# A change to a kernel

A Trainium2 kernel in Tile. Each change is traced through the code before it is run; then its result is given, and at the end why.

## The inputs

From the reference program:

~~~python
kernel_name = 'mk_sandwich_d1_jaxref_r8_143cb6'
~~~

The reference program's inputs, by name, type and shape:

~~~text
L0_attn_u: float32 [4, 1024, 256]
L0_attn_in_proj_kernel: float32 [256, 1288]
L0_attn_conv1d_weight: float32 [768, 4]
L0_attn_conv1d_bias: float32 [768]
L0_attn_dt_bias: float32 [8]
L0_attn_A_log: float32 [8]
L0_attn_D: float32 [8]
L0_attn_norm_weight: float32 [512]
L0_attn_out_proj_kernel: float32 [512, 256]
L0_ffn_gate_W_packed: int32 [2048, 128]
L0_ffn_gate_scales: float32 [2048, 8]
L0_ffn_up_W_packed: int32 [2048, 128]
L0_ffn_up_scales: float32 [2048, 8]
L0_ffn_down_W_packed: int32 [256, 1024]
L0_ffn_down_scales: float32 [256, 64]
~~~

## The kernel

This version passes the check below. Parts that the changes do not touch are left out, as marked.

~~~python
import math
from contextlib import ExitStack
import concourse.bass as bass
import concourse.tile as tile
from concourse import mybir
from concourse._compat import with_exitstack
F32 = mybir.dt.float32
I32 = mybir.dt.int32
U8 = mybir.dt.uint8
F8 = mybir.dt.float8e4
AF = mybir.ActivationFunctionType
ALU = mybir.AluOpType
PSUM = bass.MemoryType.PSUM
P = 128
EPS = 1e-5
NB, L, DM = 4, 1024, 256
DI, NH, HD, DS = 512, 8, 64, 128
DPROJ = 2 * DI + 2 * DS + NH
NF = (DI + 2 * DS) // P
SEGS = [(0, 0, 256), (0, 256, 256)] + [(b, 0, 512) for b in range(1, NB)] + \
    [(b, 512, 512) for b in range(NB)]
TMAX = 512
CMAX = TMAX // P
HALF = TMAX // 2
EARLY = 60000.0
FRONT = 2 + 1 + NF
MASKED = -1.0e30
MLP = 2048
NN = MLP // P
C0, C1 = 0.7978845608028654, 0.044715
class View:
    def __init__(self, buf, chain=()):
        self.buf, self.chain = buf, chain
    def __getitem__(self, at):
        return View(self.buf, self.chain + (lambda a: a[at],))
    def rearrange(self, *p, **k):
        return View(self.buf, self.chain + (lambda a: a.rearrange(*p, **k),))
    def bitcast(self, *p):
        return View(self.buf, self.chain + (lambda a: a.bitcast(*p),))
    def unsqueeze(self, *p):
        return View(self.buf, self.chain + (lambda a: a.unsqueeze(*p),))
    def to_broadcast(self, *p):
        return View(self.buf, self.chain + (lambda a: a.to_broadcast(*p),))
    def partition_broadcast(self, *p):
        return View(self.buf, self.chain + (lambda a: a.partition_broadcast(*p),))
    def on(self, slot):
        a = slot
        for f in self.chain:
            a = f(a)
        return a
class Buffer:
    def __init__(self, pool, kind):
        self.pool, self.slot, self.left, self.product = pool, None, 0, None
        self.kind = kind
        self.touched = []
class Pool:
    def __init__(self, slots, ahead=1):
        self.slots, self.ahead = slots, ahead
        self.free = [(0.0, k) for k in range(len(slots))]
        self.waiting, self.full = [], set()
    def get(self, kind=None):
        b = Buffer(self, kind)
        self.waiting.append(b)
        return View(b)
    def may_start(self, b):
        if b.slot is not None:
            return 0.0
        if not self.free:
            return None
        at = 0
        while at < self.ahead and at < len(self.waiting) and self.waiting[at] is not b:
            at += 1
        if at >= self.ahead or at >= len(self.waiting) or (at > 0 and len(self.free) < 2):
            return None
        return min(self.free)[0]
    def take(self, b):
        when, b.slot = min(self.free)
        assert b.kind != "seeded" or b.slot in self.full
        (self.full.add if b.kind else self.full.discard)(b.slot)
        self.free.remove((when, b.slot))
        self.waiting.remove(b)
class Step:
    pass
SLACK = {"SP": 1500.0, **{(e, "PE"): 600.0 for e in ("DVE", "ACT", "POOL")},
# ... lines 85 to 103 left out
class Recorder:
    ENGINES = {"tensor": "PE", "vector": "DVE", "scalar": "ACT", "gpsimd": "POOL", "sync": "SP"}
    def __init__(self, nc):
        self.nc, self.steps, self.key, self.floor = nc, [], None, 0.0
    def __getattr__(self, engine):
        if engine not in self.ENGINES:
            raise AttributeError(engine)
        return Queue(self, engine)
    def add(self, engine, name, args, kwargs):
        st = Step()
        st.engine, st.name, st.args, st.kwargs = engine, name, args, kwargs
        st.at, st.key, st.floor = len(self.steps), self.key, self.floor
        outs, ins = [], []
# ... lines 117 to 119 left out
        for k, a in kwargs.items():
            if isinstance(a, View):
                (outs if k in ("out", "accum_out") else ins).append(a)
        if name == "matmul" and not kwargs.get("start", True):
            ins.append(outs[0])
        before = {}
        st.buffers = []
        for write, views in ((False, ins), (True, outs)):
            for v in views:
                b = v.buf
                if b not in st.buffers:
                    st.buffers.append(b)
                a = v.on(b.pool.slots[0])
                for lo, hi in spans(a):
                    for lo2, hi2, w2, s2 in b.touched:
                        if s2 is not st and lo < hi2 and lo2 < hi and (write or w2):
                            flows = w2 and not write
                            before[s2] = before.get(s2, False) or flows
                        elif a.space == bass.MemoryType.PSUM and s2.engine != engine:
                            before.setdefault(s2, False)
        for write, views in ((False, ins), (True, outs)):
            for v in views:
                for lo, hi in spans(v.on(v.buf.pool.slots[0])):
                    if write:
                        v.buf.touched = [t for t in v.buf.touched
                                         if not (lo <= t[0] and t[1] <= hi and t[3] is not st)]
                    v.buf.touched.append((lo, hi, write, st))
        if engine == "PE":
            if outs[0].buf.product is not None:
                before.setdefault(outs[0].buf.product, False)
            outs[0].buf.product = st
        for b in st.buffers:
            b.left += 1
        st.before = before
        st.shapes = [tuple(v.on(v.buf.pool.slots[0]).shape) for v in outs + ins]
        st.pointers = sum(isinstance(kwargs.get(k), View) for k in ("bias", "scale"))
        st.space = [v.on(v.buf.pool.slots[0]).space for v in ins]
        st.bytes = 4
        for d in st.shapes[0]:
            st.bytes *= d
        st.n = max([1] + [self.width(s) for s in st.shapes])
        st.busy, st.after = self.weigh(st)
        self.steps.append(st)
        return st
    @staticmethod
    def width(shape):
        n = 1
        for d in shape[1:]:
            n *= d
        return n
    @staticmethod
    def weigh(st):
        e, n = st.engine, st.n
        if e == "PE":
            cols = Recorder.width(st.shapes[0])
            if st.name == "transpose":
                return max(109.0, cols * 0.42), 220.0
            return 2 * max(109.0, cols * 0.837), 220.0
        if e == "DVE":
            if st.name == "bn_stats":
                return 60 + n * 1.05, 130.0
            if st.name == "tensor_scalar" and bass.MemoryType.PSUM not in st.space:
                return 70 + n * 0.53, 130.0
            return 65 + n * 1.05 + (0 if st.name == "tensor_tensor" else 20), 130.0
        if e == "ACT":
            if st.name == "dma_start":
                return 500.0, 0.0
            acc = 93 if "accum_out" in st.kwargs else 0
            return 110 + n * 0.72 + 75 * st.pointers + acc, 160.0
        if e == "POOL":
            if ALU.pow in st.args:
                return 523.0, 70.0
            if st.name == "affine_select":
                return 40 + n * 1.0, 70.0
            return (250 if n < 40 else 60 + n * 1.9), 70.0
        return 60.0, 0.0
    def issue(self, tc, rank, patience):
        steps = self.steps
        follows = [[] for _ in steps]
        for st in steps:
            st.missing = len(st.before)
            st.ready = st.floor
            st.rank = rank(st)
            for b in st.before:
                follows[b.at].append(st)
        open_ = {e: [] for e in self.ENGINES.values()}
        for st in steps:
            if not st.missing:
                open_[st.engine].append(st)
        free = {e: 0.0 for e in open_}
        wires = {}
        order = []
        while len(order) < len(steps):
            best = None
            for e, sts in open_.items():
                when = {}
                for st in sts:
                    starts = [b.pool.may_start(b) for b in st.buffers]
                    if None not in starts:
                        when[st] = max(starts + [st.ready, free[e]])
                if when:
                    first = min(when.values()) + patience(e, min(when.values()))
                    pick = min((st for st in when if when[st] <= first),
                               key=lambda st: (st.rank, st.at))
                    if best is None or when[pick] < best[0]:
                        best = when[pick], pick
            assert best is not None, "the buffers do not suffice"
            t, st = best
            e = st.engine
            st.start = t
            free[e] = t + st.busy
            st.end = free[e] + st.after
            if st.name == "dma_start":
                begin = max(free[e], wires.get(e, 0.0))
                wires[e] = begin + st.bytes / 250.0
                st.end = wires[e] + 1900.0
            for b in st.buffers:
                if b.slot is None:
                    b.pool.take(b)
                b.left -= 1
                b.until = max(getattr(b, "until", 0.0), st.end)
                if not b.left:
                    b.pool.free.append((b.until, b.slot))
            open_[e].remove(st)
            order.append(st)
            for f in follows[st.at]:
                flows = f.before[st]
                if e == "PE" and f.engine == "PE":
                    r = st.start
                elif f.engine != e:
                    r = st.end + SLACK.get(e, SLACK.get((e, f.engine), 0.0))
                elif flows:
                    r = st.end
                else:
                    r = st.start
                f.ready = max(f.ready, r)
                f.missing -= 1
                if not f.missing:
                    open_[f.engine].append(f)
        self.order = order
        with tc.manual_schedule():
            for st in order:
                real = lambda a: a.on(a.buf.pool.slots[a.buf.slot]) if isinstance(a, View) else a
                getattr(getattr(self.nc, st.queue), st.name)(
                    *[real(a) for a in st.args], **{k: real(a) for k, a in st.kwargs.items()})
class Queue:
    def __init__(self, rec, queue):
        self.rec, self.queue = rec, queue
    def __getattr__(self, name):
        def call(*args, **kwargs):
            st = self.rec.add(Recorder.ENGINES[self.queue], name, args, kwargs)
            st.queue = self.queue
            return st
        return call
def rank(st):
    kind, s = st.key
    if kind == "ffn":
        return 25 + 10 * s if st.engine == "PE" else 5
    if kind == "down":
        return 27 + 10 * s
    return {"load": 0, "small": 11, "mix": 10 + 10 * s if s < 2 else 10 * s - 10, "w": 14 + 10 * s, "z": 13}[kind]
@with_exitstack
def mamba_ffn_kernel(
    ctx: ExitStack,
    tc: tile.TileContext,
    u: bass.AP,
    w_in: bass.AP,
    conv_w: bass.AP,
    conv_b: bass.AP,
    dt_bias: bass.AP,
    a_log: bass.AP,
    d_skip: bass.AP,
    norm_w: bass.AP,
    w_out: bass.AP,
    g_pack: bass.AP,
    g_scale: bass.AP,
    u_pack: bass.AP,
    u_scale: bass.AP,
    d_pack: bass.AP,
    d_scale: bass.AP,
    out: bass.AP,
):
    r = Recorder(tc.nc)
    sb = ctx.enter_context(tc.tile_pool(name="sb", bufs=1))
    psum = ctx.enter_context(tc.tile_pool(name="psum", bufs=1, space=PSUM))
    hbm = ctx.enter_context(tc.tile_pool(name="hbm", bufs=1, space=bass.MemoryType.DRAM))
    def pool(name, shape, k=1, ahead=2, of=None, dtype=F32):
        of = of or sb
        return Pool([of.tile(shape, dtype, name=f"{name}{j}") for j in range(k)], ahead)
    def fixed(name, shape):
        return pool(name, shape).get()
    def given(ap):
        return Pool([ap]).get()
    u, w_in, conv_w, conv_b, dt_bias, a_log, d_skip, norm_w, w_out = map(
        given, (u, w_in, conv_w, conv_b, dt_bias, a_log, d_skip, norm_w, w_out))
    g_pack, g_scale, u_pack, u_scale, d_pack, d_scale, out = map(
        given, (g_pack, g_scale, u_pack, u_scale, d_pack, d_scale, out))
    banks_a = pool("a", [P, 512], 2, 3, psum)
    banks_f = pool("f", [P, 512], 4, 2, psum)
    banks_d = pool("d", [P, 512], 2, 2, psum)
    pools = {
        "x": pool("x", [P, CMAX, DM], 3), "xnT": pool("xnT", [P, 2, TMAX]),
        "xc": pool("xc", [P, NF, TMAX]), "xn": pool("xn", [P, DM], 2, 3), "th": pool("th", [P, TMAX], 3, 3),
        "sz": pool("sz", [P, DI], 3), "e": pool("e", [P, NH, P], 2), "xt": pool("xt", [P, DI], 2),
        "bt": pool("bt", [P, DS], 2), "xdt": pool("xdt", [P, NH, HD], 2),
        "xw": pool("xw", [P, NH, HD], 2), "y": pool("y", [P, NH, HD], 3),
        "yo": pool("yo", [P, NH, HD]), "yT": pool("yT", [P, DI], 2), "xf": pool("xf", [P, 2, P], 2),
        "xfT": pool("xfT", [P, 2, TMAX], 2), "act": pool("act", [P, HALF], 3, 3),
        "fo": pool("fo", [P, DM], 2), "cst": pool("cst", [CMAX * NH, P], 2),
        "rows": pool("rows", [CMAX * NH, P], 2, of=hbm), "dec": pool("dec", [P, 3 * CMAX * NH], 2),
        "edge": pool("edge", [P, NF, 3], 2), "part": pool("part", [P, NF, 3], 2),
        **{k + who: pool(k + who, shape, 4, 4) for who in "mf"
           for k, shape in (("mv", [P, CMAX, 2]), ("st", [P, 6]), ("rs", [P, CMAX]))},
        "one": pool("one", [P, 1], 24, 8),
        **{k: pool(k, [P, CMAX * NH], 2)
           for k in ("dtv", "dte", "dtz", "dtz2", "dt", "da", "ncs", "dtd")},
    }
    def get(tag):
        return pools[tag].get()
    def rows_of(s):
        b, t0, T = SEGS[s]
        return b * L + t0, T
    shared = {}
    def by_segment(s, tag, cut):
        if s > 1:
            return cut(get(tag), slice(0, SEGS[s][2]))
        if tag not in shared:
            shared[tag] = get(tag)
        return cut(shared[tag], slice(SEGS[s][1], SEGS[s][1] + SEGS[s][2]))
    xs = {}
    def load_x(s):
        r0, T = rows_of(s)
        x = by_segment(s, "x", lambda t, c: t[:, c.start // P : c.stop // P, :])
        r.floor = (0.0, 12000.0, 30000.0)[min(s, 2)]
        r.sync.dma_start(out=x, in_=u[r0 : r0 + T, :].rearrange("(i p) d -> p i d", p=P))
        r.floor = 0.0
        xs[s] = x
    win = fixed("win", [P, 2, DPROJ])
    def load_win(c0, c1, queue=r.sync):
        queue.dma_start(out=win[:, :, c0:c1],
                         in_=w_in[:, c0:c1].rearrange("(k p) m -> p k m", p=P))
    r.key = ("load", 0)
    load_x(0)
    load_win(2 * DI, DPROJ)
    load_win(DI, 2 * DI)
    small_loads = {}
    for name, shape, src in (("dtb", [P, NH], dt_bias), ("aneg", [P, NH], a_log),
                             ("cw", [P, NF, 4], conv_w), ("cb", [P, NF], conv_b),
                             ("dsk", [P, NH], d_skip), ("nw", [P, DI // P], norm_w)):
        t = small_loads[name] = fixed(name, shape)
        if name == "cw":
            src = src.rearrange("p (f k) -> p f k", k=4)
        elif name in ("dtb", "aneg", "dsk"):
            src = src[0].partition_broadcast(P)
        r.scalar.dma_start(out=t, in_=src)
    dtb, aneg, cw, cb, dsk, nw = [small_loads[k] for k in ("dtb", "aneg", "cw", "cb", "dsk", "nw")]
    ident = fixed("ident", [P, P])
    r.gpsimd.memset(ident, 0.0)
    r.gpsimd.affine_select(out=ident, in_=ident, compare_op=ALU.not_equal, fill=1.0, base=0,
                           pattern=[[-1, P]], channel_multiplier=1)
    mhalf = fixed("mhalf", [P, CMAX])
    r.gpsimd.memset(mhalf, -0.5)
    upper = fixed("upper", [P, P])
    r.gpsimd.memset(upper, 1.0)
    r.gpsimd.affine_select(out=upper, in_=upper, compare_op=ALU.is_ge, fill=0.0,
                           base=0, pattern=[[1, P]], channel_multiplier=-1)
    lower = fixed("lower", [P, P])
    r.gpsimd.memset(lower, 1.0)
    r.gpsimd.affine_select(out=lower, in_=lower, compare_op=ALU.is_gt, fill=0.0,
                           base=0, pattern=[[-1, P]], channel_multiplier=1)
    ones = fixed("ones", [P, P])
    r.gpsimd.memset(ones, 1.0)
    wo = fixed("wo", [P, DI // P, DM])
    wide = fixed("wide", [P, 4 * MLP])
    wg, wu = [wide[:, j * 2 * MLP : (j + 1) * 2 * MLP].rearrange("p (k n) -> p k n", k=2)
              for j in range(2)]
    nblk = 2 * 7 * HALF
    blocks = [wide[:, j * nblk : (j + 1) * nblk].rearrange("p (m b c) -> p m b c", m=2, b=7)
              for j in range(2)]
    xsum = wide[:, 2 * nblk : 2 * nblk + 4 * HALF].rearrange("p (k c) -> p k c", k=4)
    sums = fixed("sums", [P, 4, HALF])
    stock = pool("stock", [NN // 4, P, 2, 7, HALF], of=hbm).get()
    wd = fixed("wd", [P, 2, MLP])
    state = [fixed(f"state{b}", [P, DI]) for b in range(NB)]
    tails = [fixed(f"tail{b}", [P, NF, 3]) for b in range(NB)]
    big = [fixed(f"big{j}", [P, 2 * MLP]) for j in range(2)]
    def over_heads(v, n):
        return v.unsqueeze(2).to_broadcast([P, NH, n])
    def little(tag, n):
        return get(tag)[:, :n]
    def rstd_of(var, n, factor=1.0):
        v = get("rsm")[:, :n]
        r.gpsimd.tensor_scalar(v, var, factor, EPS * factor, ALU.mult, ALU.add)
        r.gpsimd.tensor_tensor(v, v, mhalf[:, :n], ALU.pow)
        return v
    def stats_of(rows, who="m"):
        n = len(rows)
        mv = get("mv" + who)[:, :n, :]
        for i, row in enumerate(rows):
            st = get("st" + who)
            r.vector.bn_stats(st, row)
            r.vector.bn_aggr(mv[:, i, :], st)
        return mv
    def prepare_small():
        r.scalar.activation(aneg, aneg, AF.Exp)
        r.vector.tensor_scalar_mul(aneg, aneg, -1.0)
        r.vector.tensor_scalar_mul(cw, cw, 0.5)
        r.vector.tensor_scalar_mul(cb, cb, 0.5)
    def prepare_z():
        load_win(0, DI, r.scalar)
        for kk in range(2):
            r.scalar.activation(win[:, kk, 0:DI], win[:, kk, 0:DI], AF.Copy, scale=0.5)
    def prepare_wo():
        r.scalar.dma_start(out=wo, in_=w_out.rearrange("(c p) m -> p c m", p=P))
        n = DI // P
        mean = fixed("mean", [P, n])
        for c in range(n):
            r.scalar.activation(wo[:, c, :], wo[:, c, :], AF.Identity, scale=nw[:, c : c + 1],
                                accum_out=mean[:, c : c + 1])
        r.gpsimd.tensor_scalar(mean, mean, 1.0 / DM, 0.0, ALU.mult, ALU.add)
        for c in range(n):
            r.gpsimd.tensor_tensor(wo[:, c, :], wo[:, c, :],
                                   mean[:, c : c + 1].to_broadcast([P, DM]), ALU.subtract)
    def unpack(pack, scale, room, dst, queues, own, spare=None):
        w, sc = room[:, :MLP].bitcast(I32), room[:, MLP:]
        queues[0].dma_start(out=w, in_=pack)
        queues[1].dma_start(out=sc, in_=scale.unsqueeze(1).to_broadcast([8, 16, MLP]))
        if spare is None:
            by, lo, hi = [get("th") for _ in range(3)]
        else:
            by, lo, hi = [spare[:, k * 512 : (k + 1) * 512] for k in range(3)]
        sg = get("yo").rearrange("p h c -> p (h c)").bitcast(I32)
        r.scalar.copy(by.bitcast(U8), w.bitcast(U8).rearrange("p (n k) -> p n k", k=4)[:, :, 0])
        by, lo, hi = by.bitcast(I32), lo.bitcast(I32), hi.bitcast(I32)
        r.vector.tensor_scalar(lo, by, 0x07070707, 2, ALU.bitwise_and, ALU.logical_shift_left)
        r.vector.tensor_scalar(sg, by, 4, 0x80808080 - (1 << 32),
                               ALU.logical_shift_left, ALU.bitwise_and)
        r.vector.tensor_tensor(lo, lo, sg, ALU.bitwise_or)
        r.vector.tensor_scalar(hi, by, 2, 0x1C1C1C1C, ALU.logical_shift_right, ALU.bitwise_and)
        r.vector.tensor_scalar(sg, by, 0x80808080 - (1 << 32), None, ALU.bitwise_and)
        r.vector.tensor_tensor(hi, hi, sg, ALU.bitwise_or)
        for q in range(4):
            cols = slice(q * 512, (q + 1) * 512)
            for par, codes in enumerate((lo, hi)):
                (r.vector if q < own else r.gpsimd).tensor_tensor(
                    dst[:, par, cols], codes.bitcast(F8)[:, cols], sc[:, cols], ALU.mult)
    def weight_sums():
        for m, w in enumerate((wg, wu)):
            for b, (kk, c0) in enumerate(((0, 0), (1, 0), (1, MLP // 2))):
                r.sync.dma_start(
                    out=stock[:, :, m, b, :].rearrange("k p c -> p k c"),
                    in_=w[:, kk, c0 : c0 + MLP // 2].rearrange("p (k c) -> p k c", c=HALF))
            for k in range(NN // 4):
                lo = slice(k * HALF, (k + 1) * HALF)
                hi = slice(MLP // 2 + k * HALF, MLP // 2 + (k + 1) * HALF)
                a11, a12, a21, a22 = w[:, 0, lo], w[:, 1, lo], w[:, 0, hi], w[:, 1, hi]
                t = sums
                r.gpsimd.tensor_tensor(t[:, 0, :], a21, a22, ALU.add)
                r.gpsimd.tensor_tensor(t[:, 1, :], t[:, 0, :], a11, ALU.subtract)
                r.gpsimd.tensor_tensor(t[:, 2, :], a11, a21, ALU.subtract)
                r.gpsimd.tensor_tensor(t[:, 3, :], a12, t[:, 1, :], ALU.subtract)
                r.sync.dma_start(out=stock[k, :, m, 3:7, :], in_=t)
    xfT = {}
    def mixer(s):
        b, t0, T = SEGS[s]
        NC = T // P
        W = NC * NH
        v_ = {}
        def ps_a():
            v_["n"] = v_.get("n", 0) + 1
            if s == 0:
                return banks_f.get()
            return (banks_d if s == 1 and v_["n"] % 2 else banks_a).get()
        def norm_in():
            x = v_["x"] = xs[s]
# ... lines 495 to 507 left out
        def step_sizes():
            xnT = v_["xnT"]
            pdt = ps_a()
            for i in range(NC):
                for kk in range(2):
                    r.tensor.matmul(pdt[:, i * NH : (i + 1) * NH],
                                     lhsT=xnT[:, kk, i * P : (i + 1) * P],
                                     rhs=win[:, kk, DPROJ - NH : DPROJ],
                                     start=(kk == 0), stop=(kk == 1))
            v = little("dtv", W)
            r.vector.tensor_tensor(v.rearrange("p (i h) -> p i h", h=NH),
                                    pdt[:, :W].rearrange("p (i h) -> p i h", h=NH),
                                    dtb.unsqueeze(1).to_broadcast([P, NC, NH]), ALU.add)
            e = little("dte", W)
            r.vector.scalar_tensor_tensor(e, v, -1.0, v, ALU.mult, ALU.max)
            r.scalar.activation(e, e, AF.Exp, scale=-1.0)
            z = little("dtz", W)
            r.vector.tensor_scalar(z, e, 2.0, None, ALU.add)
            r.vector.reciprocal(z, z)
            r.vector.tensor_tensor(z, z, e, ALU.mult)
            z2 = little("dtz2", W)
            r.vector.tensor_tensor(z2, z, z, ALU.mult)
            r.vector.tensor_scalar(e, z2, 1.0 / 17.0, None, ALU.mult)
            for k in (15, 13, 11, 9, 7, 5, 3):
                r.vector.scalar_tensor_tensor(e, e, 1.0 / k, z2, ALU.add, ALU.mult)
            r.vector.scalar_tensor_tensor(e, e, 1.0, z, ALU.add, ALU.mult)
            r.vector.tensor_scalar(e, e, 2.0, None, ALU.mult)
            dt = v_["dt"] = little("dt", W)
            r.vector.scalar_tensor_tensor(dt, v, 0.0, e, ALU.max, ALU.add)
            da = v_["da"] = little("da", W)
            r.vector.tensor_tensor(da.rearrange("p (i h) -> p i h", h=NH),
                                    dt.rearrange("p (i h) -> p i h", h=NH),
                                    aneg.unsqueeze(1).to_broadcast([P, NC, NH]), ALU.mult)
        def decays():
            dt, da = v_["dt"], v_["da"]
            pct = ps_a()
            r.tensor.matmul(pct[:W, :P], lhsT=da, rhs=upper, start=True, stop=True)
            cst = get("cst")[:W, :]
            r.scalar.copy(cst, pct[:W, :P])
            rows = v_["rows"] = get("rows")[:W, :]
            r.sync.dma_start(out=rows, in_=cst)
            pcs = ps_a()
            for j, m in enumerate((upper, lower, ones)):
                r.tensor.matmul(pcs[:, j * W : (j + 1) * W], lhsT=m, rhs=da,
                                 start=True, stop=True)
            dec = get("dec")[:, : 3 * W]
            r.scalar.activation(dec, pcs[:, : 3 * W], AF.Exp)
            dec = v_["dec"] = dec.rearrange("p (a w) -> p a w", a=3)
            ncs = v_["ncs"] = little("ncs", W)
            r.vector.tensor_scalar(ncs, pcs[:, :W], -1.0, None, ALU.mult)
            dtd = v_["dtd"] = little("dtd", W)
            r.vector.tensor_tensor(dtd, dt, dec[:, 1, :], ALU.mult)
        def carried():
# ... lines 561 to 566 left out
            for k in range(3):
                n = 3 - k
                to = part if k else edge
                r.gpsimd.tensor_tensor(to[:, :, :n], tail[:, :, k:],
                                        cw[:, :, k : k + 1].to_broadcast([P, NF, n]), ALU.mult)
                if k:
                    r.gpsimd.tensor_tensor(edge[:, :, :n], edge[:, :, :n], part[:, :, :n],
                                            ALU.add)
        def features(f):
            xnT, xc = v_["xnT"], v_["xc"]
            pp = ps_a()
            for kk in range(2):
                r.tensor.matmul(pp[:, :T], lhsT=win[:, kk, DI + f * P : DI + (f + 1) * P],
                                 rhs=xnT[:, kk, :], start=(kk == 0), stop=(kk == 1))
            h = xc[:, f, :]
            r.scalar.activation(h, pp[:, :T], AF.Identity, scale=cw[:, f, 3:4],
                                 bias=cb[:, f : f + 1])
            if t0 + T < L:
                r.scalar.copy(tails[b][:, f, :], pp[:, T - 3 : T])
            if t0 > 0:
                r.vector.tensor_tensor(h[:, 0:3], h[:, 0:3], v_["edge"][:, f, :], ALU.add)
# ... lines 588 to 591 left out
            th = get("th")[:, :T]
            r.scalar.activation(th, h, AF.Tanh)
            r.vector.scalar_tensor_tensor(h, th, 1.0, h, ALU.add, ALU.mult)
        def inner(i):
            if i == 0 and s + 1 < len(SEGS) and s + 1 not in xs:
                load_x(s + 1)
            xnT, xc = v_["xnT"], v_["xc"]
            tok = slice(i * P, (i + 1) * P)
            hs = slice(i * NH, (i + 1) * NH)
            last = t0 + T == L and i == NC - 1
            n = f"{s}_{i}"
            e_ = v_["e", i] = get("e")
            r.sync.dma_start(out=e_, in_=v_["rows"][hs, :].partition_broadcast(P))
            r.gpsimd.affine_select(out=e_, in_=e_, compare_op=ALU.is_ge, fill=MASKED, base=0,
                                    pattern=[[0, NH], [1, P]], channel_multiplier=-1)
            for h in range(NH):
                j = i * NH + h
                r.scalar.activation(e_[:, h, :], e_[:, h, :], AF.Exp,
                                     bias=v_["ncs"][:, j : j + 1])
            px = ps_a()
            for f in range(4):
                r.tensor.transpose(px[:, f * P : (f + 1) * P], xc[:, f, tok], ident)
            xt = get("xt")
            r.scalar.copy(xt, px)
            xt = xt.rearrange("p (h c) -> p h c", c=HD)
            xdt = v_["xdt", i] = get("xdt")
            r.vector.tensor_tensor(xdt, xt, over_heads(v_["dt"][:, hs], HD), ALU.mult)
            if not last:
                xw = v_["xw", i] = get("xw")
                r.vector.tensor_tensor(xw, xt, over_heads(v_["dtd"][:, hs], HD), ALU.mult)
            y = v_["y", i] = get("y")
            r.gpsimd.tensor_tensor(y, xt, over_heads(dsk, HD), ALU.mult)
            pgb = ps_a()
            r.tensor.matmul(pgb[:, :P], lhsT=xc[:, 4, tok], rhs=xc[:, 5, tok],
                             start=True, stop=True)
            r.tensor.transpose(pgb[:, P : 2 * P], xc[:, 4, tok], ident)
            bt = v_["bt", i] = get("bt")
            r.scalar.copy(bt, pgb[:, P : 2 * P])
            r.vector.tensor_tensor(e_, e_, pgb[:, :P].unsqueeze(1).to_broadcast([P, NH, P]),
                                    ALU.mult)
        def gate(i):
            xnT = v_["xnT"]
            tok = slice(i * P, (i + 1) * P)
            pz = ps_a()
            for kk in range(2):
                r.tensor.matmul(pz, lhsT=xnT[:, kk, tok], rhs=win[:, kk, 0:DI],
                                 start=(kk == 0), stop=(kk == 1))
            sz = v_["sz", i] = get("sz")
            r.scalar.activation(sz, pz, AF.Tanh)
            r.vector.scalar_tensor_tensor(sz, sz, 1.0, pz, ALU.add, ALU.mult)
# ... lines 642 to 672 left out
        def gated(i):
            n = f"{s}_{i}"
            yf = v_["y", i].rearrange("p h c -> p (h c)")
            sz = v_["sz", i]
            r.vector.tensor_tensor(yf, yf, sz, ALU.mult)
            ssq = v_["ssq", i] = get("one")
            r.scalar.activation(sz, yf, AF.Square, accum_out=ssq)
            pyT = ps_a()
            for c in range(4):
                r.tensor.transpose(pyT[:, c * P : (c + 1) * P], yf[:, c * P : (c + 1) * P], ident)
            yT = v_["yT", i] = get("yT")
            r.scalar.copy(yT, pyT)
# ... lines 685 to 706 left out
        def turned(i):
            if i == 0:
                xfT[s] = by_segment(s, "xfT", lambda t, c: t[:, :, c])
            pfT = ps_a()
            for kk in range(2):
                r.tensor.transpose(pfT[:, kk * P : (kk + 1) * P], v_["xf", i][:, kk, :], ident)
            r.scalar.copy(xfT[s][:, :, i * P : (i + 1) * P],
                           pfT[:, : 2 * P].rearrange("p (k t) -> p k t", k=2))
# ... lines 715 to 729 left out
    def gelu(a, g):
        r.scalar.activation(a, g, AF.Square, scale=math.sqrt(C1))
        r.vector.scalar_tensor_tensor(a, a, 1.0, g, ALU.add, ALU.mult)
        r.scalar.activation(a, a, AF.Tanh, scale=C0)
        r.vector.scalar_tensor_tensor(a, a, 1.0, g, ALU.add, ALU.mult)
    def ffn(s):
        b, t0, T = SEGS[s]
        r0, _ = rows_of(s)
        NC = T // P
# ... lines 739 to 745 left out
        v_ = {}
        def widen(n):
            cols = slice(n * P, (n + 1) * P)
            bank = banks_f.get("full")
            for m, w in enumerate((wg, wu)):
                for kk in range(2):
                    r.tensor.matmul(bank[:, m * T : (m + 1) * T], lhsT=w[:, kk, cols],
                                    rhs=xfT[s][:, kk, :], start=(m == 0 and kk == 0),
                                    stop=(kk == 1), skip_group_check=True)
            a = get("act")
            gelu(a, bank[:, :T])
            r.vector.tensor_tensor(at[:, n, :], a, bank[:, T : 2 * T], ALU.mult)
        def fetch(k):
            r.sync.dma_start(out=blocks[k % 2], in_=stock[k])
        def token_sums():
            x = xfT[s]
            t = v_["sums"] = xsum
            b11, b12 = x[:, 0, :HALF], x[:, 0, HALF:]
            b21, b22 = x[:, 1, :HALF], x[:, 1, HALF:]
            r.vector.tensor_tensor(t[:, 0, :], b12, b11, ALU.subtract)
            r.vector.tensor_tensor(t[:, 1, :], b22, t[:, 0, :], ALU.subtract)
            r.vector.tensor_tensor(t[:, 2, :], b22, b12, ALU.subtract)
            r.vector.tensor_tensor(t[:, 3, :], b21, t[:, 1, :], ALU.subtract)
            v_["raw"] = b11, b21, b22
        def product(m, j, out, blk, x, start=False):
            r.tensor.matmul(out, lhsT=blocks[j // 2 % 2][:, m, blk, j % 2 * P : j % 2 * P + P],
                            rhs=x, start=start, stop=True, skip_group_check=True)
        def seven(m, j, c22=None):
            b11, b21, b22 = v_["raw"]
            t1, t2, t3, t4 = [v_["sums"][:, k, :] for k in range(4)]
# ... lines 776 to 791 left out
        def widen_pair(j):
            g = big[1][:, j % 2 * 2 * TMAX : (j % 2 + 1) * 2 * TMAX]
            a = big[1][:, (j % 2 + 2) * 2 * TMAX : (j % 2 + 3) * 2 * TMAX]
            one, two = seven(0, j, g[:, HALF : 2 * HALF])
            r.scalar.copy(g[:, :HALF], one[:, :HALF])
            r.scalar.copy(g[:, TMAX:], two)
            gelu(a, g)
            one, two = seven(1, j)
            r.vector.tensor_tensor(at[j % 4][:, :TMAX], a[:, :TMAX], one, ALU.mult)
            r.vector.tensor_tensor(at[j % 4][:, TMAX:], a[:, TMAX:], two, ALU.mult)
        def narrow(tiles):
            r.key = ("down", s)
            if not tiles[0]:
                v_["pd"] = [banks_d.get() for i in range(0, NC, 2)]
            for i in range(NC):
                pd = v_["pd"][i // 2][:, i % 2 * DM : (i % 2 + 1) * DM]
                for n in tiles:
                    tt, par = divmod(n, 2)
                    r.tensor.matmul(pd, lhsT=inter[n][i], rhs=wd[:, par, tt * DM : (tt + 1) * DM],
                                    start=(n == 0 and i % 2 == 0), stop=(n == NN - 1),
                                    skip_group_check=True)
            r.key = ("ffn", s)
        def finish(i):
            x = xs[s]
            pd = v_["pd"][i // 2][:, i % 2 * DM : (i % 2 + 1) * DM]
            om = stats_of([pd], "f")
            q = get("rsf")[:, 0:1]
            r.gpsimd.tensor_scalar(q, om[:, 0, 1:2], 1.0, EPS * 2.0 ** -10, ALU.mult, ALU.add)
            r.gpsimd.tensor_tensor(q, q, mhalf[:, 0:1], ALU.pow)
            o = get("fo")
            r.vector.tensor_scalar(o, pd, om[:, 0, 0:1], q, ALU.subtract, ALU.mult)
            r.gpsimd.tensor_tensor(o, o, x[:, i, :], ALU.add)
            r.sync.dma_start(out=out[r0 + i * P : r0 + (i + 1) * P, :], in_=o)
        if s < 2:
            steps = [lambda n=n: widen(n) for n in range(NN)]
            steps += [lambda n=n: narrow((n,)) for n in range(NN)]
        else:
            steps = [token_sums]
            for j in range(NN // 2):
                if j % 2 == 0:
                    steps.append(lambda k=j // 2: fetch(k))
                steps.append(lambda j=j: widen_pair(j))
                steps.append(lambda j=j: narrow((j, j + 8)))
        return steps + [lambda i=i: finish(i) for i in range(NC)]
    r.key = ("small", 0)
    prepare_small()
    ns = len(SEGS)
    mix = [mixer(s) for s in range(ns)]
    def do(kind, s, steps):
        for step in steps:
            r.key = (kind, s)
            step()
    do("mix", 0, mix[0][:FRONT])
    r.key = ("w", 0)
    r.floor = 3000.0
    unpack(u_pack, u_scale, big[1], wu, (r.sync, r.scalar), 0, wd[:, 1, :])
    r.key = ("z", 0)
    prepare_z()
    r.key = ("w", 0)
    unpack(g_pack, g_scale, big[0], wg, (r.scalar, r.scalar), 2, wd[:, 0, :])
    r.key = ("z", 0)
    prepare_wo()
    load_x(1)
    do("mix", 0, mix[0][FRONT:])
    do("mix", 1, mix[1][:FRONT])
    do("mix", 1, mix[1][FRONT:])
    for s in range(ns):
        steps = ffn(s)
        if s == 0:
            do("ffn", 0, steps[:4])
            r.key, r.floor = ("w", 1), 22000.0
            unpack(d_pack, d_scale, big[1], wd, (r.sync, r.sync), 0)
            r.floor = 0.0
            steps = steps[4:]
        do("ffn", s, steps)
        if s == 0:
            r.key = ("w", 2)
            weight_sums()
        if s + 2 < ns:
            do("mix", s + 2, mix[s + 2])
    r.issue(tc, rank, lambda e, at: 150.0 if at < EARLY else 30.0)
def kernel(**inputs):
    import numpy as np
    import concourse.bacc as bacc
    from concourse.bass_utils import run_bass_kernel_spmd
    g = {k: np.asarray(v) for k, v in inputs.items()}
    def by_feature(a):
        k = a.reshape(a.shape[0] // P, P, -1)
        return k.transpose(1, 0, 2).reshape(P, -1)
    def by_row(a):
        return a.reshape(MLP // 256, P, 2, -1).transpose(3, 0, 2, 1).reshape(-1, MLP)
    def by_tile(a):
        return a.reshape(8, -1, DM).transpose(1, 0, 2).reshape(-1, MLP)
    ins = [
        ("u", g["L0_attn_u"].reshape(NB * L, DM)),
        ("w_in", g["L0_attn_in_proj_kernel"]),
# ... lines 888 to 893 left out
        ("w_out", g["L0_attn_out_proj_kernel"]),
        ("g_pack", by_row(g["L0_ffn_gate_W_packed"])),
        ("g_scale", by_row(g["L0_ffn_gate_scales"])),
        ("u_pack", by_row(g["L0_ffn_up_W_packed"])),
        ("u_scale", by_row(g["L0_ffn_up_scales"])),
        ("d_pack", by_tile(g["L0_ffn_down_W_packed"].T)),
        ("d_scale", by_tile(g["L0_ffn_down_scales"].T)),
    ]
    nc = bacc.Bacc("TRN2", target_bir_lowering=False, num_devices=1)
    arrays, args = {}, []
    for name, a in ins:
        a = np.ascontiguousarray(a)
        arrays[f"in_{name}_dram"] = a
        args.append(nc.dram_tensor(f"in_{name}_dram", a.shape, mybir.dt.from_np(a.dtype),
                                   kind="ExternalInput").ap())
    args.append(nc.dram_tensor("out_dram", (NB * L, DM), F32, kind="ExternalOutput").ap())
# ... lines 910 to 914 left out
~~~

## The check

Each version is built for the chip and then run in the instruction-level simulator with its race detector on. The run must end, and the outputs must be finite and agree with the reference within bounds. A version can fail by a data race, a semaphore race, a deadlock, NaN or inf, wrong values, a read of memory that it has not written, or a refusal by the build. The simulator fills memory that was never written with NaN and refuses most reads of bytes that still belong to an earlier tile. Tile gives a tile its slot at its first write; tiles of one tag take their slots in the order in which the code first writes them, while other ready work may be reordered; a deadlock over slots is found when the kernel is built.

## Change 1, to the kernel above

~~~diff
--- before.py
+++ after.py
@@ -152,6 +152,8 @@
             b.left += 1
         st.before = before
         st.shapes = [tuple(v.on(v.buf.pool.slots[0]).shape) for v in outs + ins]
+        st.repeats = any(x == 0 and n > 1 for v in ins for x, n in
+                         v.on(v.buf.pool.slots[0]).ap)
         st.pointers = sum(isinstance(kwargs.get(k), View) for k in ("bias", "scale"))
         st.space = [v.on(v.buf.pool.slots[0]).space for v in ins]
         st.bytes = 4
@@ -187,6 +189,8 @@
             acc = 93 if "accum_out" in st.kwargs else 0
             return 110 + n * 0.72 + 75 * st.pointers + acc, 160.0
         if e == "POOL":
+            if st.name == "memset":
+                return 60 + n * 1.2, 70.0
             if ALU.pow in st.args:
                 return 523.0, 70.0
             if st.name == "affine_select":
@@ -207,7 +211,7 @@
             if not st.missing:
                 open_[st.engine].append(st)
         free = {e: 0.0 for e in open_}
-        wires = {}
+        wires = 0.0
         order = []
         while len(order) < len(steps):
             best = None
@@ -227,12 +231,11 @@
             t, st = best
             e = st.engine
             st.start = t
-            free[e] = t + st.busy
+            free[e] = t + st.busy * (1.0 if e == "PE" and t < EARLY else 1.0)
             st.end = free[e] + st.after
             if st.name == "dma_start":
-                begin = max(free[e], wires.get(e, 0.0))
-                wires[e] = begin + st.bytes / 250.0
-                st.end = wires[e] + 1900.0
+                wires = max(free[e], wires) + st.bytes / (130.0 if st.repeats else 330.0)
+                st.end = wires + 1900.0
             for b in st.buffers:
                 if b.slot is None:
                     b.pool.take(b)
@@ -277,7 +280,7 @@
         return 25 + 10 * s if st.engine == "PE" else 5
     if kind == "down":
         return 27 + 10 * s
-    return {"load": 0, "small": 11, "mix": 10 + 10 * s if s < 2 else 10 * s - 10, "w": 14 + 10 * s, "z": 13}[kind]
+    return {"load": 0, "small": 11, "mix": 10 + 10 * s if s < 2 else 10 * s - 10, "w": 14 + 10 * s, "z": 13, "const": 12}[kind]
 @with_exitstack
 def mamba_ffn_kernel(
     ctx: ExitStack,
@@ -350,7 +353,7 @@
     def load_x(s):
         r0, T = rows_of(s)
         x = by_segment(s, "x", lambda t, c: t[:, c.start // P : c.stop // P, :])
-        r.floor = (0.0, 12000.0, 30000.0)[min(s, 2)]
+        r.floor = (0.0, 26000.0, 40000.0)[min(s, 2)]
         r.sync.dma_start(out=x, in_=u[r0 : r0 + T, :].rearrange("(i p) d -> p i d", p=P))
         r.floor = 0.0
         xs[s] = x
@@ -371,7 +374,7 @@
             src = src.rearrange("p (f k) -> p f k", k=4)
         elif name in ("dtb", "aneg", "dsk"):
             src = src[0].partition_broadcast(P)
-        r.scalar.dma_start(out=t, in_=src)
+        r.sync.dma_start(out=t, in_=src)
     dtb, aneg, cw, cb, dsk, nw = [small_loads[k] for k in ("dtb", "aneg", "cw", "cb", "dsk", "nw")]
     ident = fixed("ident", [P, P])
     r.gpsimd.memset(ident, 0.0)
@@ -379,6 +382,7 @@
                            pattern=[[-1, P]], channel_multiplier=1)
     mhalf = fixed("mhalf", [P, CMAX])
     r.gpsimd.memset(mhalf, -0.5)
+    r.key = ("const", 0)
     upper = fixed("upper", [P, P])
     r.gpsimd.memset(upper, 1.0)
     r.gpsimd.affine_select(out=upper, in_=upper, compare_op=ALU.is_ge, fill=0.0,
@@ -387,8 +391,18 @@
     r.gpsimd.memset(lower, 1.0)
     r.gpsimd.affine_select(out=lower, in_=lower, compare_op=ALU.is_gt, fill=0.0,
                            base=0, pattern=[[-1, P]], channel_multiplier=1)
+    masked = fixed("masked", [P, P])
+    r.gpsimd.memset(masked, 0.0)
+    r.gpsimd.affine_select(out=masked, in_=masked, compare_op=ALU.is_ge, fill=MASKED,
+                           base=0, pattern=[[1, P]], channel_multiplier=-1)
     ones = fixed("ones", [P, P])
     r.gpsimd.memset(ones, 1.0)
+    spread = fixed("spread", [8, P])
+    r.gpsimd.memset(spread, 1.0)
+    r.gpsimd.affine_select(out=spread, in_=spread, compare_op=ALU.is_ge, fill=0.0,
+                           base=0, pattern=[[1, P]], channel_multiplier=-16)
+    r.gpsimd.affine_select(out=spread, in_=spread, compare_op=ALU.is_ge, fill=0.0,
+                           base=15, pattern=[[-1, P]], channel_multiplier=16)
     wo = fixed("wo", [P, DI // P, DM])
     wide = fixed("wide", [P, 4 * MLP])
     wg, wu = [wide[:, j * 2 * MLP : (j + 1) * 2 * MLP].rearrange("p (k n) -> p k n", k=2)
@@ -423,14 +437,18 @@
     def prepare_small():
         r.scalar.activation(aneg, aneg, AF.Exp)
         r.vector.tensor_scalar_mul(aneg, aneg, -1.0)
+        r.floor = 7500.0
         r.vector.tensor_scalar_mul(cw, cw, 0.5)
         r.vector.tensor_scalar_mul(cb, cb, 0.5)
-    def prepare_z():
+        r.floor = 0.0
+    def prepare_z(use):
         load_win(0, DI, r.scalar)
+        r.floor = use
         for kk in range(2):
             r.scalar.activation(win[:, kk, 0:DI], win[:, kk, 0:DI], AF.Copy, scale=0.5)
-    def prepare_wo():
+    def prepare_wo(use):
         r.scalar.dma_start(out=wo, in_=w_out.rearrange("(c p) m -> p c m", p=P))
+        r.floor = use
         n = DI // P
         mean = fixed("mean", [P, n])
         for c in range(n):
@@ -440,10 +458,14 @@
         for c in range(n):
             r.gpsimd.tensor_tensor(wo[:, c, :], wo[:, c, :],
                                    mean[:, c : c + 1].to_broadcast([P, DM]), ALU.subtract)
-    def unpack(pack, scale, room, dst, queues, own, spare=None):
+    def unpack(pack, scale, room, dst, queues, spare=None, by_product=False, use=0.0):
         w, sc = room[:, :MLP].bitcast(I32), room[:, MLP:]
         queues[0].dma_start(out=w, in_=pack)
-        queues[1].dma_start(out=sc, in_=scale.unsqueeze(1).to_broadcast([8, 16, MLP]))
+        if by_product:
+            queues[1].dma_start(out=sc[:8, :], in_=scale)
+        else:
+            queues[1].dma_start(out=sc, in_=scale.unsqueeze(1).to_broadcast([8, 16, MLP]))
+        r.floor = use
         if spare is None:
             by, lo, hi = [get("th") for _ in range(3)]
         else:
@@ -460,9 +482,13 @@
         r.vector.tensor_tensor(hi, hi, sg, ALU.bitwise_or)
         for q in range(4):
             cols = slice(q * 512, (q + 1) * 512)
+            by_column = sc[:, cols]
+            if by_product:
+                by_column = banks_d.get()
+                r.tensor.matmul(by_column, lhsT=spread, rhs=sc[:8, cols], start=True, stop=True)
             for par, codes in enumerate((lo, hi)):
-                (r.vector if q < own else r.gpsimd).tensor_tensor(
-                    dst[:, par, cols], codes.bitcast(F8)[:, cols], sc[:, cols], ALU.mult)
+                (r.vector if by_product else r.gpsimd).tensor_tensor(
+                    dst[:, par, cols], codes.bitcast(F8)[:, cols], by_column, ALU.mult)
     def weight_sums():
         for m, w in enumerate((wg, wu)):
             for b, (kk, c0) in enumerate(((0, 0), (1, 0), (1, MLP // 2))):
@@ -540,12 +566,13 @@
                                     aneg.unsqueeze(1).to_broadcast([P, NC, NH]), ALU.mult)
         def decays():
             dt, da = v_["dt"], v_["da"]
-            pct = ps_a()
-            r.tensor.matmul(pct[:W, :P], lhsT=da, rhs=upper, start=True, stop=True)
-            cst = get("cst")[:W, :]
-            r.scalar.copy(cst, pct[:W, :P])
-            rows = v_["rows"] = get("rows")[:W, :]
-            r.sync.dma_start(out=rows, in_=cst)
+            if s > 0:
+                pct = ps_a()
+                r.tensor.matmul(pct[:W, :P], lhsT=da, rhs=upper, start=True, stop=True)
+                cst = get("cst")[:W, :]
+                r.scalar.copy(cst, pct[:W, :P])
+                rows = v_["rows"] = get("rows")[:W, :]
+                r.sync.dma_start(out=rows, in_=cst)
             pcs = ps_a()
             for j, m in enumerate((upper, lower, ones)):
                 r.tensor.matmul(pcs[:, j * W : (j + 1) * W], lhsT=m, rhs=da,
@@ -601,13 +628,26 @@
             last = t0 + T == L and i == NC - 1
             n = f"{s}_{i}"
             e_ = v_["e", i] = get("e")
-            r.sync.dma_start(out=e_, in_=v_["rows"][hs, :].partition_broadcast(P))
-            r.gpsimd.affine_select(out=e_, in_=e_, compare_op=ALU.is_ge, fill=MASKED, base=0,
-                                    pattern=[[0, NH], [1, P]], channel_multiplier=-1)
+            if s == 0:
+                raw = []
+                for h in range(NH):
+                    if h % 4 == 0:
+                        bank = banks_d.get()
+                        for k in range(4):
+                            r.tensor.matmul(bank[:, k * P : (k + 1) * P], lhsT=ident, rhs=masked,
+                                            start=(k == 0), stop=False, skip_group_check=True)
+                    raw.append(bank[:, h % 4 * P : (h % 4 + 1) * P])
+                    j = i * NH + h
+                    r.tensor.matmul(raw[h], lhsT=v_["da"][:, j : j + 1].to_broadcast([P, P]),
+                                    rhs=upper, start=False, stop=True, skip_group_check=True)
+            else:
+                r.sync.dma_start(out=e_, in_=v_["rows"][hs, :].partition_broadcast(P))
+                r.gpsimd.affine_select(out=e_, in_=e_, compare_op=ALU.is_ge, fill=MASKED, base=0,
+                                        pattern=[[0, NH], [1, P]], channel_multiplier=-1)
+                raw = [e_[:, h, :] for h in range(NH)]
             for h in range(NH):
                 j = i * NH + h
-                r.scalar.activation(e_[:, h, :], e_[:, h, :], AF.Exp,
-                                     bias=v_["ncs"][:, j : j + 1])
+                r.scalar.activation(e_[:, h, :], raw[h], AF.Exp, bias=v_["ncs"][:, j : j + 1])
             px = ps_a()
             for f in range(4):
                 r.tensor.transpose(px[:, f * P : (f + 1) * P], xc[:, f, tok], ident)
@@ -842,15 +882,15 @@
             r.key = (kind, s)
             step()
     do("mix", 0, mix[0][:FRONT])
-    r.key = ("w", 0)
-    r.floor = 3000.0
-    unpack(u_pack, u_scale, big[1], wu, (r.sync, r.scalar), 0, wd[:, 1, :])
-    r.key = ("z", 0)
-    prepare_z()
-    r.key = ("w", 0)
-    unpack(g_pack, g_scale, big[0], wg, (r.scalar, r.scalar), 2, wd[:, 0, :])
-    r.key = ("z", 0)
-    prepare_wo()
+    r.key, r.floor = ("w", 0), 2500.0
+    unpack(u_pack, u_scale, big[1], wu, (r.scalar, r.scalar), wd[:, 1, :], use=14000.0)
+    r.key, r.floor = ("w", 0), 2500.0
+    unpack(g_pack, g_scale, big[0], wg, (r.scalar, r.scalar), wd[:, 0, :], True, use=18000.0)
+    r.key, r.floor = ("z", 0), 2500.0
+    prepare_z(18000.0)
+    r.key, r.floor = ("z", 0), 2500.0
+    prepare_wo(22000.0)
+    r.floor = 0.0
     load_x(1)
     do("mix", 0, mix[0][FRONT:])
     do("mix", 1, mix[1][:FRONT])
@@ -859,14 +899,15 @@
         steps = ffn(s)
         if s == 0:
             do("ffn", 0, steps[:4])
-            r.key, r.floor = ("w", 1), 22000.0
-            unpack(d_pack, d_scale, big[1], wd, (r.sync, r.sync), 0)
+            r.key, r.floor = ("w", 1), 40000.0
+            unpack(d_pack, d_scale, big[1], wd, (r.sync, r.sync), use=64000.0)
             r.floor = 0.0
             steps = steps[4:]
         do("ffn", s, steps)
         if s == 0:
-            r.key = ("w", 2)
+            r.key, r.floor = ("w", 2), 75000.0
             weight_sums()
+            r.floor = 0.0
         if s + 2 < ns:
             do("mix", s + 2, mix[s + 2])
     r.issue(tc, rank, lambda e, at: 150.0 if at < EARLY else 30.0)
~~~

### Trace

1. The hunks in order.
- `add`: new field `st.repeats`, read from the `.ap` of each input.
- `weigh`: a cost for POOL memsets.
- `issue`: `wires` becomes one float, `free[e]` gets a factor 1.0, DMA rates change.
- `rank`: kind "const" = 12.
- `load_x`: floors. Small loads move from `r.scalar` to `r.sync`.
- `r.key = ("const", 0)`; new SBUF tiles `masked` [128,128] and `spread` [8,128].
- `prepare_small`, `prepare_z`, `prepare_wo`: floors only.
- `unpack`: `by_product` loads `sc[:8, :]`, widens it by a matmul into `banks_d`, multiplies on VectorE; otherwise all products go to GpSimd.
- `decays`: `pct`, `cst`, `rows` dropped for s = 0.
- `inner`: for s = 0, `raw` is built in `banks_d` by matmuls; Exp reads PSUM into `e_`.
- Main sequence: the order becomes u, g, `prepare_z`, `prepare_wo`; floors.

2. Planner fields. `st.repeats` unpacks [step, count] pairs and feeds only the modelled time. `wires`, floors and ranks change the issue order, while `st.before` keeps every recorded dependency. `spans` and part of `add` are left out, so how a zero-step operand is bounded is not judged here.

3. Space. `masked` and `spread` add 512 bytes each per partition; the total cannot be formed. PSUM pools stay 2 + 4 + 2 = 8 banks.

4. Constants. `masked`: memset 0, keep where -p + c >= 0, else `MASKED`. This is the same predicate as the removed `affine_select` on `e_`. `spread`: keep where c - 16p >= 0 and 15 - c + 16p >= 0, so row p holds 1 on columns 16p..16p+15; p = 0 gives 0..15, p = 7 gives 112..127. Both are written whole by memset before the select reads them.

5. `by_product` values. `scale` is [8, MLP], as `unsqueeze(1).to_broadcast([8, 16, MLP])` shows. The old load put row p // 16 on partition p. The matmul gives out[m, n] = sum over k of spread[k, m]·sc[k, n] = sc[m // 16, n], the same mapping. K = 8 from partition 0, N = 512 fills one bank, `start=True, stop=True`. Only `sc[:8, cols]` is read, and the DMA writes exactly those rows. The VectorE product has one PSUM input, which is legal; the GpSimd branch gets `sc[:, cols]` in SBUF. Each term is scale × 1.0 or × 0, so the values hold.

6. `inner` for s = 0, flags by hand. T = 256, NC = 2, W = 16. Trip i = 0, h = 0: `bank = banks_d.get()`, then k = 0 writes columns 0..127 with `start=True`, and k = 1, 2, 3 write 128..511 with `start=False`. The Trainium skill, page "PSUM — Partial Sum Buffer", states that a first matmul clears the written bits of the whole 2 KiB bank on the quadrants it writes, and that a later matmul without the flag overwrites where the bit is clear and adds where it is set. M = 128 covers four quadrants. So k = 1..3 overwrite with `ident.T @ masked` = `masked` and set their bits, and stale NaN never enters a sum. The page warns of a second first-flag in one bank; there is one per bank, at k = 0.

7. Is k = 0 issued first on the bank? The k = 1..3 columns do not overlap k = 0, so spans alone would not order them. `before.setdefault(outs[0].buf.product, False)` chains every PE step on one buffer in recorded order, and the same page states that matmuls start and complete in program order. Then `raw[0..3]` are added with `start=False` onto set bits. h = 4 takes a fresh bank and repeats. The last trip, i = 1, h = 7, uses j = 15, column 15 of `da` (W = 16), bank columns 384..511.

8. Values of `raw`. out[m, n] = sum over k of da[k, j]·upper[k, n], with upper[k, n] = 1 for n >= k: the running sum of head j up to token n, equal on all m. The removed path computed `pct[w, n]` by the same sum and broadcast row j over partitions. Masked entries hold -1.0e30 plus a small sum, finite in fp32; with the bias `ncs` the Exp gives 0. The identity product adds 0 × (-1.0e30) = 0 terms only. Every `e_[:, h, :]` is written by its Exp before the VectorE multiply reads `e_`.

9. Is `v_["da"][:, j : j + 1].to_broadcast([P, P])` legal as `lhsT`? It is an SBUF fp32 operand with dim 0 stepping partitions and a column step of 0. The Trainium skill, page "TensorE: Matmul & The Clock Gate", gives a column-step range of -1,023 to 1,024 for the fast weight load, which holds 0, but that mode excludes fp32. On a zero step for an fp32 stationary operand the Trainium skill does not say. This remains an open risk of refusal, with no printed line forcing it.

10. Bank conflicts. ScalarE reads of `raw[h]` follow all five or more PE writes touching the bank? Each Exp is recorded after all eight h trips, and the branch `elif a.space == bass.MemoryType.PSUM and s2.engine != engine` orders it after the other PE steps on that buffer. The `touched` filter drops only entries covered by a later write in the chain. On slot reuse the real tiles `d0`, `d1` are the same tensors, whose accesses Tile tracks and serialises across engines per bank.

11. Removed block. `pct`, `cst`, `rows` go with their one printed reader, now under `else`. For s = 0 `ps_a` returns `banks_f.get()` whatever the counter, so the lost call shifts no choice; `v_` is per segment. `scan` is left out.

12. Can the planner stall on `banks_d` (2 slots, ahead 2)? Waiting order: four q banks of the g unpack, four banks of s = 0, s = 1 banks, `pd`. A buffer at position 1 starts only with two slots free, so the head always finds a slot once the other frees. A q bank frees after its VectorE products, which need `lo`, `hi` (from `spare`) and `sg` from the single "yo" slot. "yo" order is still u, then g, both recorded before `mix[0][FRONT:]`. An s = 0 bank frees after four Exps, which need an "e" slot (two slots, i = 0 and 1) and `ncs`, none depending on a later `banks_d` buffer. The chain always advances.

13. Moved work. `prepare_z` now follows the g unpack but precedes `gate` in recording, so the scaled `win[:, kk, 0:DI]` is ready for it. Small loads on `r.sync` are plain copies with the same destinations. The d unpack writes `wd` after the `spare` uses, ordered by overlapping spans; its "th" buffers are unchanged. `big[0]` rows 8..127 stay unwritten here, and no printed line reads them.

14. Weighing. No fault is certain. The riskiest new access is the set of `start=False` matmuls into fresh bank columns, closed by `start=(k == 0)` together with the `product` chain. The remaining doubts are the zero-step `lhsT` and the handling of these groups under `skip_group_check=True`. The version is forecast to pass.

Verdict before the run: it passes the check (chance of passing: 77 in 100).

### Result

The version passed the check.

## Why change 1 passed

A near version produced NaN or inf:

~~~text
NonfiniteError: dt.float32@d1_70_set+256:[[512, 128], [1, 128]]_acted has 1479 nonfinite elements, 9.027099609375%
~~~

From that version to this one:

~~~diff
--- before.py
+++ after.py
@@ -392,4 +392,8 @@
     r.gpsimd.affine_select(out=lower, in_=lower, compare_op=ALU.is_gt, fill=0.0,
                            base=0, pattern=[[-1, P]], channel_multiplier=1)
+    masked = fixed("masked", [P, P])
+    r.gpsimd.memset(masked, 0.0)
+    r.gpsimd.affine_select(out=masked, in_=masked, compare_op=ALU.is_ge, fill=MASKED,
+                           base=0, pattern=[[1, P]], channel_multiplier=-1)
     ones = fixed("ones", [P, P])
     r.gpsimd.memset(ones, 1.0)
@@ -630,8 +634,11 @@
                     if h % 4 == 0:
                         bank = banks_d.get()
+                        for k in range(4):
+                            r.tensor.matmul(bank[:, k * P : (k + 1) * P], lhsT=ident, rhs=masked,
+                                            start=(k == 0), stop=False, skip_group_check=True)
                     raw.append(bank[:, h % 4 * P : (h % 4 + 1) * P])
                     j = i * NH + h
                     r.tensor.matmul(raw[h], lhsT=v_["da"][:, j : j + 1].to_broadcast([P, P]),
-                                    rhs=upper, start=True, stop=True)
+                                    rhs=upper, start=False, stop=True, skip_group_check=True)
             else:
                 r.sync.dma_start(out=e_, in_=v_["rows"][hs, :].partition_broadcast(P))
@@ -642,7 +649,4 @@
                 j = i * NH + h
                 r.scalar.activation(e_[:, h, :], raw[h], AF.Exp, bias=v_["ncs"][:, j : j + 1])
-            if s == 0:
-                r.gpsimd.affine_select(out=e_, in_=e_, compare_op=ALU.is_ge, fill=0.0, base=0,
-                                        pattern=[[0, NH], [1, P]], channel_multiplier=-1)
             px = ps_a()
             for f in range(4):
~~~

The fragile place is `r.scalar.activation(e_[:, h, :], raw[h], AF.Exp, bias=v_["ncs"][:, j : j + 1])` for `s == 0`. At row m, column n its argument, before any mask, is the running sum of `da` at n minus the sum at m. `da` is never positive, since `aneg` is a negated Exp and `dt` is not negative, so the argument is positive for n < m and grows with m - n. The rule comes from the code: the mask, or another bound on the argument, must enter before the Exp.

The near version had `start=True` on the `raw[h]` matmul and zeroed `e_` only afterwards, so the Exp overflowed there. The message names a `[1, 128]` slice of `d1` at +256 with the suffix `_acted`, likely the Exp result of one head: 1479 of 128 × 128 = 16384 elements, 9.03%, fewer than the 8128 entries with n < m.

This version first writes `masked` through `lhsT=ident`, and `start=False` adds the sums onto -1.0e30, so the Exp gives 0. The seed survives because `start=(k == 0)` sets the flag once per bank. The Trainium skill, page "PSUM — Partial Sum Buffer", states that a first matmul clears the bits of the whole bank. Whether the near version's later `affine_select` would have replaced the inf on a chip is not run.

The trace in hindsight. Step 8 decided it, showing masked entries at -1.0e30 before the Exp; steps 6 and 7 showed that the seed survives the `start=False` sums. One sentence of step 13 is too wide: in `big[0]` only the `sc` half, columns `MLP:`, stays unwritten on rows 8..127, since `queues[0].dma_start(out=w, in_=pack)` fills the other half on all rows and `r.scalar.copy` reads it. The trace did not spell out that the entries with n < m can overflow when no mask enters before the Exp.

The result settles both doubts of steps 9 and 14 for the build and the simulator: the zero-step fp32 `lhsT` and the groups under `skip_group_check=True` are accepted. On the chip this is not run. Steps 2, 10, 11, 12 and 13 rested partly on left-out lines (`spans`, part of `add`, `scan`, the readers of `big[0]` in `ffn`).

To carry over. When a change moves a causal mask around an Exp of differences of running sums, check the sign of the argument on the masked side and that the mask enters before the Exp. If the mask is seeded in PSUM by matmuls, check that, after a seed and until its sums are added, no matmul on its bank and quadrants carries the start flag.
